# A change to a kernel

A Trainium2 kernel in raw Bass. Each change is traced through the code before it is run; then its result is given, and at the end why.

## The inputs

From the reference program:

~~~python
kernel_name = 'mk_recurrent_d4_jaxref_r8_c0a422'
~~~

The reference program's inputs, by name, type and shape:

~~~text
L0_attn_hidden_states: float32 [2, 1024, 128]
L0_attn_w_q: float32 [32, 128]
L0_attn_w_k: float32 [32, 128]
L0_attn_w_v: float32 [32, 128]
L0_attn_w_o: float32 [128, 32]
L0_attn_gate: float32 [1]
L0_attn_memory: float32 [32, 32]
L0_attn_memory_norm: float32 [32]
L0_ffn_cond: float32 [4, 512, 64]
L0_ffn_mask: float32 [4, 512]
L0_ffn_W_shared: float32 [128, 128]
L0_ffn_W_expert: float32 [128, 128]
L0_ffn_W_gate: float32 [128, 7]
L0_ffn_bias: float32 [128]
L1_attn_W_in: float32 [128, 512]
L1_attn_b_in: float32 [512]
L1_attn_W_xp: float32 [256, 64]
L1_attn_b_xp: float32 [64]
L1_attn_W_dt: float32 [256, 128]
L1_attn_b_dt: float32 [128]
L1_attn_W_out: float32 [256, 128]
L1_attn_b_out: float32 [128]
L1_attn_A_log: float32 [64]
L1_attn_D: float32 [128]
L1_ffn_norm_weight: float32 [128]
L1_ffn_router_w: float32 [8, 128]
L1_ffn_sw1: float32 [128, 512]
L1_ffn_sb1: float32 [512]
L1_ffn_sw2: float32 [512, 128]
L1_ffn_sb2: float32 [128]
L1_ffn_ew1: float32 [8, 128, 512]
L1_ffn_eb1: float32 [8, 512]
L1_ffn_ew2: float32 [8, 512, 128]
L1_ffn_eb2: float32 [8, 128]
L2_attn_w_G: float32 [8, 4, 128]
L2_attn_b_G: float32 [8, 4]
L2_attn_w_K: float32 [8, 64, 128]
L2_attn_w_V: float32 [8, 64, 128]
L2_attn_w_Q: float32 [8, 64, 128]
L2_attn_w_O: float32 [512, 128]
L2_attn_init_K_rec: float32 [4, 32, 64]
L2_attn_init_V_rec: float32 [4, 32, 64]
L2_ffn_W_r: float32 [128, 128]
L2_ffn_W_k: float32 [128, 128]
L2_ffn_W_v: float32 [128, 128]
L2_ffn_mu_r: float32 [128]
L2_ffn_mu_k: float32 [128]
L3_attn_w_qkv: float32 [192, 128]
L3_attn_w_out: float32 [128, 64]
L3_attn_b_out: float32 [128]
L3_ffn_router_w: float32 [16, 128]
L3_ffn_router_bias: float32 [16]
L3_ffn_up_proj: float32 [16, 128, 64]
L3_ffn_gate_proj: float32 [16, 128, 64]
L3_ffn_down_proj: float32 [16, 64, 128]
L3_ffn_sh_gate: float32 [128, 128]
L3_ffn_sh_up: float32 [128, 128]
L3_ffn_sh_down: float32 [128, 128]
~~~

## The kernel

This version passes the check below. Parts that the changes do not touch are left out, as marked.

~~~python
# ... lines 1 to 5 stand in the diff
ALU = mybir.AluOpType
ACT = mybir.ActivationFunctionType
AX = mybir.AxisListType
F32 = mybir.dt.float32
BF16 = mybir.dt.bfloat16
U32 = mybir.dt.uint32
B, T, D = 2, 1024, 128
P = 128
GT = 512
G = T // GT
# ... lines 16 to 19 left out
EPS = 1e-5
# ... lines 21 to 25 left out
HJ = H1 // P
NH, NE, L, DK = 8, 4, 32, 64
NB = T // L
GB = GT // L
E3, H3 = 16, 64
EP3 = E3 // 2
# ... lines 32 to 37 stand in the diff
         ("gate", 1)]
SMALL0 = [("mem", DM + 1), ("wo", D)]
PACK1 = [("win", 512), ("wdt", 2 * D), ("wxp", 2 * ST), ("wout", 2 * D), ("rw", E1), ("sw1", H1), ("sw2", HJ * D)]
BIAS1 = [("bin", 4), ("bdt", 1), ("bout", 1), ("dskip", 1), ("wn", 1), ("sb1", HJ), ("sb2", 1), ("eb1", E1 * HJ)]
# ... lines 42 to 46 left out
CONST = [("ident", P), ("center", P), ("mean", P), ("causal", P), ("ones", P), ("iota", E3)]
CONSTB = [("ident", P), ("above", P), ("sel_q", P), ("cage", NE * 2 * L), ("sel_p", EP3 * P), ("sel_e", NE),
          ("sel_he", NH * NE)]
def constants():
    k = np.arange(P)
    eye = np.eye(P, dtype=np.float32)
    c = dict(ident=eye, center=eye - np.float32(1 / D), mean=np.full((P, P), 1 / D, np.float32),
# ... lines 54 to 65 left out
    return (np.concatenate([c[n].astype(np.float32) for n, _ in CONST], 1),
            np.concatenate([b[n].astype(mybir.dt.np(BF16)) for n, _ in CONSTB], 1))
def columns(pack):
    at, out = 0, {}
# ... lines 70 to 73 left out
class Steps:
    def __init__(self, sem, reached):
        self.sem, self.count, self.reached = sem, 0, reached
    def step(self, *milestone, by=1):
        self.count += by
        if milestone:
            self.reached[milestone] = (self.sem.name, self.count)
        return self.sem, by
def four_layers(nc, known, x_in, cf, cb, p0, s0, p1, b1, s1, eb2, ew1, ew2, p2, bg, p3, wout3, out):
    reached = {}
    with ExitStack() as ctx:
        def sb(name, shape, dt=F32):
            return ctx.enter_context(nc.sbuf_tensor(name, shape, dt))
        sems = {}
        def sem(name):
            sems[name] = ctx.enter_context(nc.semaphore(name))
            return sems[name]
        def at(*milestone):
            name, value = known.get(milestone, ("next_x", 16))
            return sems[name], value
        def packed(tile, pack):
            where, _ = columns(pack)
# ... lines 96 to 109 left out
        W1 = packed(w1t, PACK1) | packed(w1b, BIAS1)
# ... lines 111 to 113 left out
        K, KB = packed(const, CONST), packed(constb, CONSTB)
        ident = K["ident"]
        center = K["center"]
        mean = K["mean"]
# ... lines 118 to 133 left out
        x0 = sb("x0", [P, T])
# ... lines 135 to 137 left out
        xn = [xn_a[:, 1:T + 1], xn_b[:, :], xn_a[:, 1:T + 1], xn_b[:, :]]
        sq = sb("sq", [P, 2, GT])
        rs = sb("rs", [P, 2, GT])
# ... lines 141 to 167 left out
        s1out = take([GT])
# ... lines 169 to 248 left out
        s3h = take([GT])
# ... lines 250 to 255 left out
        assert max(ends) <= ROOM, ends
        bank = [ctx.enter_context(nc.psum_tensor(f"bank{i}", [P, GT], F32)) for i in range(8)]
# ... lines 258 to 263 stand in the diff
        def gs(g):
            return slice(g * GT, (g + 1) * GT)
        def cs(c):
            return slice(c * CT, (c + 1) * CT)
        with nc.Block() as block:
            @block.sync
            def _(sp):
                xv = x_in.rearrange("b p t -> (b p) t")
                for name, pieces in (
                        ("first", ((const[:], cf), (x0[:], xv[0:P]), (w0t[:], p0), (w0s[:], s0), (w1b[:], b1),
                                   (w1s[:], s1), (w_bg[:], bg))),
                        ("one", ((w1t[:], p1), (w_eb2[:], eb2))),
                        ("experts", ((w_ew1[:], ew1), (w_ew2[:], ew2))),
                        ("three", ((w3t[:], p3), (w_out3[:], wout3)))):
# ... lines 278 to 283 stand in the diff
                pool.dma_start(w2t[:], p2).then_inc(ready["two"], 16)
                for tile, v in ((xn_a, 0.0), (vtok0, 1.0), (logit, -3e38), (state, 0.0)):
                    nc.gpsimd.memset(tile[:], v).then_inc(*once.step())
                pool.wait_ge(once.sem, once.count)
            @block.vector
            def _(dve):
                dve.wait_ge(ready["first"], 16 * 7)
                v = once_v
                def done():
                    dve.wait_ge(v.sem, v.count)
                nc.vector.tensor_scalar(half0[:], W0["bias"], 0.5, None, ALU.mult).then_inc(*v.step())
                nc.vector.tensor_scalar(half1[:, 0:4], W1["bin"], 0.5, None, ALU.mult).then_inc(*v.step())
                nc.vector.tensor_scalar(half1[:, 4:5], W1["sb2"], 0.5, None, ALU.mult).then_inc(*v.step())
                nc.vector.tensor_scalar(neg_bg[:], w_bg[:], -1.0, None, ALU.mult).then_inc(*v.step())
                nc.vector.tensor_reduce(flag[:, 2:3], W0["mnorm"], AX.X, ALU.add).then_inc(*v.step())
                done()
                nc.vector.tensor_scalar(flag[:, 2:3], flag[:, 2:3], EPS_MEM, None, ALU.is_ge).then_inc(*v.step())
                dve.wait_ge(once_a.sem, 1)
                nc.vector.tensor_scalar(flag[:, 3:4], flag[:, 3:4], 1.0, None, ALU.add).then_inc(*v.step())
                done()
                nc.vector.reciprocal(flag[:, 3:4], flag[:, 3:4]).then_inc(*v.step())
                done()
                nc.vector.tensor_tensor(flag[:, 1:2], flag[:, 3:4], flag[:, 2:3], ALU.mult).then_inc(*v.step())
# ... lines 307 to 322 stand in the diff
                    ov = out.rearrange("b p t -> (b p) t")
                    sp.wait_ge(*at("x", 1, G - 1))
                    sp.dma_start(x0[:], xv[bass.ds((B - 1 - b) * P, P)]).then_inc(next_x, 16)
                    for g in range(G):
                        sp.wait_ge(*at("x out", g))
                        sp.dma_start(ov[bass.ds(b * P, P), gs(g)], x[:, gs(g)]).then_inc(stores, 16)
                    sp.wait_ge(stores, 16 * G)
                    sp.wait_ge(next_x, 16)
                @block.tensor
                def _(pe):
                    now = [0]
                    growing = set()
                    def step(*m):
                        growing.discard(m)
                        return prog["tensor", now[0]].step(*m)
                    def fresh(ring, *job):
                        while True:
                            i = rings[ring][turn[ring] % 4]
                            turn[ring] += 1
                            if owner.get(i) not in growing:
                                break
                        if job[0] in ("ff", "s", "o3"):
                            growing.add(job)
                        if i in owner:
                            pe.wait_ge(*at(*owner[i], "read"))
                        owner[i] = job
                        reached[job + ("bank",)] = i
                        return bank[i]
# ... lines 351 to 358 stand in the diff
                        pe.wait_ge(*at("sq", l, g))
                        mm(fresh("quick", "var", l, g)[:], mean[:], sq[:, g]).then_inc(*step("var", l, g))
                    def head(l, g):
                        norm(l, g)
# ... lines 363 to 369 stand in the diff
                        for c in range(C):
                            i = mm(o[:, c * KVG:(c + 1) * KVG], xg[:, cs(c)], W0["wkvg"])
                        i.then_inc(*step("kvg0", g))
                        ff = fresh("slow", "ff", 0, g)
                        mm(ff[:], W0["wsh"], xg, stop=False)
# ... lines 375 to 379 left out
                        o = fresh("slow", "kv0", g)
# ... lines 381 to 394 left out
                        for c in range(C):
                            i = mm(ff[:, cs(c)], ysc[:, g, c], ident[:], start=False, stop=c == C - 1)
                        i.then_inc(*step("ff", 0, g))
# ... lines 398 to 415 left out
                        o = fresh("slow", "s", 0, g)
                        pe.wait_ge(*at("comb0", g))
                        mm(o[:], S0["wo"], comb0[:, g]).then_inc(*step("s", 0, g))
                    def layer1(g):
                        xg = xn[1][:, gs(g)]
                        o = fresh("quick", "rt1", g)
                        pe.wait_ge(*at("nm", g))
                        for c in range(C):
                            t = slice(g * GT + c * CT, g * GT + (c + 1) * CT)
                            i = mm(o[:, c * E1:(c + 1) * E1], nm[:, t], W1["rw"])
                        i.then_inc(*step("rt1", g))
# ... lines 427 to 433 stand in the diff
                            for j in range(HJ):
                                w = W1["sw1"][:, cs(j)] if e == E1 else w_ew1[:, e, cs(j)]
                                mm(fresh("quick", "h1", g, e, j)[:], w, nm[:, gs(g)]).then_inc(*step("h1", g, e, j))
                        def second(e):
                            h = hid[:, e % 2]
                            if e == E1:
                                pe.wait_ge(*at("hid", g, e, 2))
                                pe.wait_ge(*at("hid", g, e, 3))
                                for j in range(HJ):
                                    i = mm(ff[:], W1["sw2"][:, cs(j)], h[:, j], start=False, stop=False)
                                i.then_inc(*step("eo", g, e))
                                return
                            o = fresh("slow", "eo", g, e)
# ... lines 447 to 453 left out
                        first(0)
                        o = fresh("quick", "dt", g)
                        pe.wait_ge(*at("xi", g, 1))
                        for j in range(2):
                            i = mm(o[:], W1["wdt"][:, cs(j)], xi[:, j, gs(g)], start=j == 0, stop=j == 1)
                        i.then_inc(*step("dt", g))
                        o = fresh("quick", "bx", g)
                        for j in range(2):
                            i = mm(o[0:ST], W1["wxp"][:, j * ST:(j + 1) * ST], xi[:, j, gs(g)], start=j == 0,
# ... lines 463 to 468 stand in the diff
                        pe.wait_ge(*at("delta", g))
                        mm(o[0:ST], mean[:, 0:ST], dab[:]).then_inc(*step("md", g))
                        second(0)
                        first(2)
                        variance(*coming)
# ... lines 474 to 476 left out
                        mm(o[:], ones[:], states[:, gs(g)]).then_inc(*step("ss", g))
# ... lines 478 to 482 left out
                        first(3)
                        pe.wait_ge(*at("cbt_s", g))
                        mm(ff[:], w_eb2[:], cbt1[:, g], stop=False)
# ... lines 486 to 488 left out
                        for j in range(2):
                            i = mm(o[:], W1["wout"][:, cs(j)], xi[:, j, gs(g)], start=j == 0, stop=j == 1)
                        i.then_inc(*step("wo1", g))
                        for e in range(4, E1 + 1):
                            first(e)
# ... lines 494 to 498 left out
                        for c in range(C):
                            i = mm(ff[:, cs(c)], acc[:, c], ident[:], start=False, stop=c == C - 1)
                        i.then_inc(*step("ff", 1, g))
                    def gates(g):
                        if g == 0:
                            pe.wait_ge(ready["two"], 32)
                        pe.wait_ge(*at("xn", 2, g))
                        mm(fresh("quick", "gt", g)[0:32], W2["wg"], xn[2][:, gs(g)]).then_inc(*step("gt", g))
                    def layer2_rec(g):
                        xg = xn[2][:, gs(g)]
# ... lines 509 to 609 left out
                    def entry3(g):
                        xg = xn[3][:, gs(g)]
                        if g == 0:
                            pe.wait_ge(ready["three"], 32)
                        pe.wait_ge(*at("xn", 3, g))
# ... lines 615 to 625 left out
                    def layer3(g):
# ... lines 627 to 660 left out
                        def first(k):
# ... lines 662 to 665 left out
                        def weights(k):
                            o = fresh("slow", "cb3", g, k)
                            pe.wait_ge(*at("ct3_s", g))
                            mm(o[:], sel_p[:, k], ct3[:, g]).then_inc(*step("cbb3", g, k))
                        def second(k):
                            pe.wait_ge(*at("hh3", g, k))
                            w = W3["shd"] if k == EP3 else W3["down"][:, cs(k)]
                            i = mm(ff[:], w, hh3[:, k % 3], start=k == EP3, stop=k == EP3 - 1)
                            i.then_inc(*(step("ff", 3, g) if k == EP3 - 1 else step("dn3", g, k)))
                        units = [EP3] + list(range(EP3))
                        entry = entry3(1)
                        for i in range(len(units) + 2):
                            if i < len(units):
                                first(units[i])
                            if i == 2:
                                ob = fresh("slow", "o3", g)
                                ff = fresh("slow", "ff", 3, g)
                                o = fresh("slow", "ct3", g)
# ... lines 684 to 686 left out
                                    j = nc.tensor.transpose(ct_out[:, cs(c)], cb3[:, g * C + c], identb[:])
                                j.then_inc(*step("ct3", g))
                            if g == 0 and i == 1:
# ... lines 690 to 695 stand in the diff
                                turned(i // 2)
                            if 2 <= i <= len(units):
                                weights(units[i - 1])
# ... lines 699 to 702 left out
                            if 6 <= i and g == 0:
                                next(entry, None)
                            if i == len(units):
# ... lines 706 to 708 left out
                                    j = nc.tensor.transpose(o[0:DK, cs(c)], ot3[:, g % 2, c], ident[:])
                                j.then_inc(*step("ob3", g))
# ... lines 711 to 723 stand in the diff
                        layer1(g)
                    now[0] = 2
                    for g in range(G):
# ... lines 727 to 729 left out
                    for g in range(G):
                        layer3(g)
                def psum(*job):
                    return bank[known.get(job + ("bank",), 0)]
                @block.scalar
                def _(act):
                    now = [0]
                    def step(*m):
                        return prog["scalar", now[0]].step(*m)
                    def after(*needs):
                        s = prog["scalar", now[0]]
                        if not s.count and now[0]:
                            s = prog["scalar", now[0] - 1]
                        if s.count:
                            act.wait_ge(s.sem, s.count)
                        for m in needs:
                            act.wait_ge(*at(*m))
# ... lines 747 to 753 stand in the diff
                        fn(called[:], mean[:, 0:1], ACT.Ln).then_inc(*step())
                        after(("var", l, g))
                        fn(rs[:, g], psum("var", l, g)[:], ACT.Ln, bias=EPS).then_inc(*step("var", l, g, "read"))
                        if l == 1:
                            fn(rs2[:], psum("var", l, g)[:], ACT.Ln, bias=EPS * EPS_RMS, scale=1 + EPS_RMS).then_inc(
                                *step())
                            reached[("var", l, g, "read")] = (s_now().sem.name, s_now().count)
                    def powers(l, g):
                        after()
                        fn(rs[:, g], rs[:, g], ACT.Exp, scale=-0.5).then_inc(*step("rs", l, g))
                        if l == 1:
                            fn(rs2[:], rs2[:], ACT.Exp, scale=-0.5).then_inc(*step("rs2", g))
                    def rsqrt(l, g):
                        logs(l, g)
                        powers(l, g)
                    def s_now():
                        return prog["scalar", now[0]]
                    def norm(l, g):
                        square(l, g)
                        rsqrt(l, g)
                    def gate(l, g, src, bias, *needs):
                        after(*needs, *([("x", l + 1, 0) if l < 3 else ("x out", 0)] if g else []))
                        fn(tz[:], src, ACT.Tanh, scale=0.5, bias=bias).then_inc(*step("tz", l, g))
                    def layer0(g):
                        after(("qk0", g))
                        qk = psum("qk0", g)[0:2 * DM]
                        fn(ek[:, g], qk, ACT.Relu, scale=-1.0).then_inc(*step())
                        after()
                        fn(ek[:, g], ek[:, g], ACT.Exp, scale=-1.0).then_inc(*step("ek", g))
                        yield
                        after(("kvg0", g))
                        kv = psum("kvg0", g)[:, 0:C * KVG].rearrange("p (c k) -> p c k", k=KVG)
                        fn(vtok0[:, g * C:(g + 1) * C, 0:DM], kv[:, :, DM:2 * DM], ACT.Copy).then_inc(
                            *step("vtok0", g))
                        fn(et[:, g], kv[:, :, 0:DM], ACT.Relu, scale=-1.0).then_inc(*step())
                        after()
                        fn(et[:, g], et[:, g], ACT.Exp, scale=-1.0).then_inc(*step("et", g))
                        yield
                        after(("gdiff", g))
                        fn(gw[:, g * C:(g + 1) * C, 1], gw[:, g * C:(g + 1) * C, 0], ACT.Exp).then_inc(
                            *step("gexp", g))
                        yield
                        after(("ff", 0, g))
                        fn(tz0[:, g], psum("ff", 0, g)[:], ACT.Tanh, scale=0.5, bias=half0[:]).then_inc(*step("tz", 0, g))
                        yield
                        after(("ct0", g))
                        fn(comb0[:, g], psum("ct0", g)[0:DM], ACT.Copy).then_inc(*step("comb0", g))
                        reached[("ct0", g, "read")] = reached[("comb0", g)]
                    def layer1(g):
                        def relus(e):
                            for j in range(1, HJ, 2):
# ... lines 805 to 810 left out
                                bias = W1["sb1"][:, j:j + 1] if e == E1 else W1["eb1"][:, e * HJ + j:e * HJ + j + 1]
                                fn(hid[:, e % 2, j], psum("h1", g, e, j)[:], ACT.Relu, bias=bias).then_inc(
# ... lines 813 to 815 left out
                        fn(pr[:, g * C:(g + 1) * C], psum("rt1", g)[:, 0:C * E1].rearrange(
                            "p (c k) -> p c k", k=E1), ACT.Exp, scale=-1.0).then_inc(*step("rt1", g, "read"))
                        for j in range(4):
                            after(("xr", g, j), *([("tx1", g, j - 2)] if j >= 2 else [("tx1", 0, j + 2)] if g else []))
                            fn(tx[:, j % 2], psum("xr", g, j)[:], ACT.Tanh, scale=0.5,
                               bias=half1[:, j:j + 1]).then_inc(*step("tx", g, j))
                        relus(0)
                        after(("dt", g))
                        fn(dab[:], psum("dt", g)[:], ACT.Abs, bias=W1["bdt"]).then_inc(*step("dabs", g))
                        after()
                        fn(dab[:], dab[:], ACT.Exp, scale=-1.0).then_inc(*step())
                        after()
                        fn(dab[:], dab[:], ACT.Ln, bias=1.0).then_inc(*step("dab", g))
                        after(("bx", g))
                        fn(bx[:, gs(g)], psum("bx", g)[0:ST], ACT.Identity, bias=S1["bxp"]).then_inc(
                            *step("bx", g, "read"))
                        fn(xd[:], xn[1][:, gs(g)], ACT.Identity, bias=W1["bout"], scale=W1["dskip"]).then_inc(
# ... lines 833 to 837 left out
                        fn(decay[:, gs(g)], psum("md", g)[0:ST], ACT.Exp, scale=neg_a[:]).then_inc(
# ... lines 839 to 853 left out
                    def gates(g):
                        after(("gt", g), *([("g3", 0)] if g else []))
                        fn(gfm[:, 0], psum("gt", g)[0:32], ACT.Exp, scale=-1.0, bias=neg_bg[:]).then_inc(
                            *step("gt", g, "read"))
                    def layer2_rec(g):
                        if g == 0:
                            after(("x", 2, 1))
                        def query(j):
                            after(("q2", g, j), *([("s2", 0, GB - 1)] if g else []))
                            for half in range(2):
                                fn(qf[:, :, 2 * j + half], psum("q2", g, j)[half * 64:half * 64 + 64].rearrange(
                                    "p (l q) -> p l q", q=L), ACT.Copy, scale=DK ** -0.5).then_inc(*step("qf", g, j))
                            reached[("q2", g, j, "read")] = reached[("qf", g, j)]
                        def decays(e):
                            after(("ga", g, e), *([("rec", 0, NE - 1)] if g else []))
                            fn(abc[:, e, :, 1:L + 1],
                               psum("ga", g, e)[:].rearrange("p (l c) -> p l c", c=L), ACT.Relu, scale=-1.0,
                               bias=1.0).then_inc(*step("abc", g, e))
# ... lines 872 to 891 left out
                    def layer2_att(g):
                        after(("r2", g))
                        fn(tr[:], psum("r2", g)[:], ACT.Tanh, scale=0.5).then_inc(*step("r2", g, "read"))
# ... lines 895 to 897 left out
                        fn(kr[:], kr[:], ACT.Square).then_inc(*step("kr", g))
# ... lines 899 to 904 left out
                        def probs(l):
# ... lines 906 to 911 left out
                            for hg in range(2):
                                fn(prob[:, l % 4, hg], psum("s2", g, l)[:, hg * 256:hg * 256 + 256], ACT.Exp,
                                   bias=smx[:, l % 4, hg:hg + 1],
# ... lines 915 to 926 left out
                        for l in range(GB + 4):
                            if l == 6:
                                after(("of", g), *([("x", 3, 0)] if g else []))
                                fn(tz[:], of[:], ACT.Tanh, scale=0.25).then_inc(*step("tz", 2, g))
# ... lines 931 to 938 left out
                    def entry3(g):
                        after(("qk3", g), *([("gkv", 1, NE * NH - 1)] if g == 0 else []))
                        fn(q3[:, gs(g)], psum("qk3", g)[0:DK], ACT.Copy, scale=DK ** -0.5).then_inc(*step())
                        fn(k3[:, gs(g)], psum("qk3", g)[DK:P], ACT.Copy).then_inc(*step("k3", g))
# ... lines 943 to 949 left out
                        fn(w3s[:, g * C:(g + 1) * C, 1], w3s[:, g * C:(g + 1) * C, 0], ACT.Exp).then_inc(
                            *step("gexp3", g))
                    def layer3(g):
                        def probs(c):
# ... lines 954 to 959 left out
                            for k in range(halves):
                                keys = min(GT, (n + 1) * CT - k * GT)
                                fn(p3b[:, n % 2, k * GT:k * GT + keys], psum("s3", n, k)[:, 0:keys], ACT.Exp,
                                   bias=sm3[:, n, 0:1], accum_out=sm3[:, n, 1 + k:2 + k]).then_inc(
# ... lines 964 to 974 left out
                        units = [EP3] + list(range(EP3))
# ... lines 976 to 978 left out
                        for i in range(len(units) + 2):
                            if i < len(units):
# ... lines 981 to 987 left out
                                fn(tg3[:, i % 2], psum("gate3", g, k)[:], ACT.Tanh, scale=0.5).then_inc(
# ... lines 989 to 993 left out
                                reached[("ct3", g, "read")] = reached[("ct3_s", g)]
                            if g == 0 and i == 1:
# ... lines 996 to 1001 stand in the diff
                                turned(i // 2)
                            if i >= 7 and g == 0:
                                next(ahead, None)
                            if i == len(units):
                                after(("ob3", g))
# ... lines 1007 to 1018 stand in the diff
                    now[0] = 2
                    for g in range(G):
# ... lines 1021 to 1023 left out
                    for g in range(G):
                        layer3(g)
                @block.vector
                def _(dve):
                    now = [0]
                    v = nc.vector
                    def step(*m):
                        return prog["vector", now[0]].step(*m)
                    def after(*needs):
                        s = prog["vector", now[0]]
                        if not s.count and now[0]:
                            s = prog["vector", now[0] - 1]
                        if s.count:
                            dve.wait_ge(s.sem, s.count)
                        for m in needs:
                            dve.wait_ge(*at(*m))
                    def norm(l, g):
                        after(("rs", l, g), *([("x", l, g)] if l else []))
                        v.tensor_tensor(xn[l][:, gs(g)], psum("xc", l, g)[:], rs[:, g], ALU.mult).then_inc(
                            *step("xn", l, g))
                        reached[("xc", l, g, "read")] = reached[("xn", l, g)]
                        if l == 1:
                            dve.wait_ge(*at("rs2", g))
                            v.scalar_tensor_tensor(nm[:, gs(g)], psum("xc", l, g)[:], W1["wn"], rs2[:], ALU.mult,
                                                   ALU.mult).then_inc(*step("nm", g))
                            reached[("xc", l, g, "read")] = reached[("nm", g)]
                    def add_up(l, g):
                        after()
                        v.tensor_tensor(x[:, gs(g)], (x if l else x0)[:, gs(g)], hz[:], ALU.add).then_inc(
                            *step(*(("x", l + 1, g) if l < 3 else ("x out", g))))
                    def finish(l, g, gated, scale):
                        after(("s", l, g))
                        v.scalar_tensor_tensor(hz[:], psum("s", l, g)[:], scale, gated, ALU.mult, ALU.mult).then_inc(
                            *step("s", l, g, "read"))
                        add_up(l, g)
                    def merge(l, g, half_s, bias):
                        after(("ff", l, g), ("tz", l, g))
                        v.scalar_tensor_tensor(hz[:], psum("ff", l, g)[:], bias, half_s, ALU.add, ALU.mult).then_inc(
                            *step("ff", l, g, "read"))
                        after()
                        v.scalar_tensor_tensor(hz[:], tz[:], 1.0, hz[:], ALU.add, ALU.mult).then_inc(*step())
                        add_up(l, g)
                    def layer0(g):
# ... lines 1067 to 1130 left out
                        v.tensor_scalar(gz0[:, g], psum("ff", 0, g)[:], W0["bias"], 0.5, ALU.add, ALU.mult).then_inc(
# ... lines 1132 to 1181 left out
                    def layer1(g):
                        def inner(j):
                            after(("tx1", g, j), *([("zp", 0)] if g and j >= 2 else []))
                            dst = xi[:, j, gs(g)] if j < 2 else sr[:, j - 2]
                            v.scalar_tensor_tensor(dst, psum("xr", g, j)[:], W1["bin"][:, j:j + 1], hx[:, j % 2], ALU.add,
                                                   ALU.mult).then_inc(*step("xi", g, j))
                            reached[("xr", g, j, "read")] = reached[("xi", g, j)]
                        def relus(e):
                            for j in range(0, HJ, 2):
# ... lines 1191 to 1196 left out
                                bias = W1["sb1"][:, j:j + 1] if e == E1 else W1["eb1"][:, e * HJ + j:e * HJ + j + 1]
                                v.tensor_scalar(hid[:, e % 2, j], psum("h1", g, e, j)[:], bias, 0.0, ALU.add,
# ... lines 1199 to 1211 left out
                        routing = route1(g)
                        for j in range(4):
                            inner(j)
# ... lines 1215 to 1220 stand in the diff
                            *step("dt", g, "read"))
                        relus(1)
                        after(("dab", g))
                        v.tensor_tensor(dab[:], dab[:], dpos[:], ALU.add).then_inc(*step("delta", g))
                        for _ in routing:
                            pass
                        after(("decay", g), ("bx", g, "read"))
                        v.tensor_tensor_scan(states[:, gs(g)], decay[:, gs(g)], bx[:, gs(g)],
# ... lines 1229 to 1233 left out
                        norm(*((1, 1) if g == 0 else (2, 0)))
                        relus(3)
                        after(("wo1", g), ("ssum", g))
                        v.tensor_tensor(s1out[:], psum("wo1", g)[:], ssum[:], ALU.mult).then_inc(
                            *step("wo1", g, "read"))
                        after(("xd", g))
                        v.tensor_tensor(s1out[:], s1out[:], xd[:], ALU.add).then_inc(*step())
                        after()
                        v.tensor_scalar(s1out[:], s1out[:], 0.5, None, ALU.mult).then_inc(*step("s", 1, g))
                        ahead = gates(0)
                        if g:
                            dve.wait_ge(ready["two"], 32)
                        for e in range(4, E1 + 1):
                            weigh(e - 2)
                            relus(e)
                            if g:
                                next(ahead, None)
                                next(ahead, None)
                                if e == E1:
# ... lines 1253 to 1259 stand in the diff
                        v.tensor_copy(rec[:, 0, 1:L + 1], init).then_inc(*step())
                        v.tensor_copy(rec[:, 1:NB + 1, 0], init).then_inc(*step())
# ... lines 1262 to 1285 left out
                    def shift(g):
                        after(*([("v2", 0)] if g else []))
                        now_, before = xn[2][:, gs(g)], xn_a[:, g * GT:(g + 1) * GT]
# ... lines 1289 to 1306 left out
                    def layer2_rec(g):
                        side = shift(g)
                        for n in range(NE * NH):
# ... lines 1310 to 1321 left out
                            v.tensor_tensor(xs[:, n % 3], psum("gb", g, n)[:], xn[2][:, gs(g)], ALU.mult).then_inc(
# ... lines 1323 to 1332 left out
                    def layer2_att(g):
# ... lines 1334 to 1355 left out
                        if g:
                            dve.wait_ge(ready["three"], 32)
                        for l in range(GB + 7):
                            if l >= 8 if g == 0 else l in (6, 7) or l >= 10:
                                next(ahead, None)
                            if l < GB:
                                maxima(l)
                            if 4 <= l <= 8:
                                next(side, None)
# ... lines 1365 to 1369 left out
                    def route3(g):
# ... lines 1371 to 1399 left out
                        yield
                        after()
# ... lines 1402 to 1407 stand in the diff
                            halves = (n + 4) // 4
                            for k in range(halves):
# ... lines 1410 to 1430 left out
                        def inner(i, k):
# ... lines 1432 to 1440 left out
                            elif g:
                                needs.append(("ff", 3, 0))
# ... lines 1443 to 1451 left out
                            reached[("cb3", g, k, "read")] = reached[("hh3", g, k)]
                        units = [EP3] + list(range(EP3))
# ... lines 1454 to 1466 stand in the diff
                                scaled()
                            if 2 <= i <= len(units):
                                weigh(units[i - 1])
                            for _ in range(ROUTE3_STEPS[g].get(i, 0)):
                                next(routing, None)
# ... lines 1472 to 1481 stand in the diff
                    for g in range(G):
                        layer1(g)
                    now[0] = 2
                    for g in range(G):
# ... lines 1486 to 1488 left out
                    for g in range(G):
                        layer3(g)
                @block.gpsimd
                def _(pool):
                    now = [1]
                    def step(*m):
                        return prog["gpsimd", now[0]].step(*m)
                    for g in range(G):
                        for j in range(4):
                            pool.wait_ge(*at("tx", g, j))
                            if j >= 2:
                                pool.wait_ge(*at("xi", g, j - 2))
                            elif g:
                                pool.wait_ge(*at("xi", 0, j + 2))
                            nc.gpsimd.tensor_scalar(hx[:, j % 2], tx[:, j % 2], 1.0, 0.5, ALU.add, ALU.mult).then_inc(
                                *step("tx1", g, j))
                        pool.wait_ge(*at("xi", g, 3))
                        pool.wait_ge(*at("bx", g))
                        nc.gpsimd.tensor_tensor(xi[:, 0, gs(g)], xi[:, 0, gs(g)], sr[:, 0], ALU.mult).then_inc(
                            *step())
                        nc.gpsimd.tensor_tensor(xi[:, 1, gs(g)], xi[:, 1, gs(g)], sr[:, 1], ALU.mult).then_inc(
                            *step("z", g))
                        reached[("zp", g)] = reached[("z", g)]
                    now[0] = 2
                    for g in range(G):
                        for l in range(GB):
                            pool.wait_ge(*at("rc2", g, l))
                            nc.gpsimd.tensor_tensor(prob[:, l % 4], prob[:, l % 4],
                                                    smx[:, l % 4, 4:6].rearrange("p (a b) -> p a b", b=1).to_broadcast(
                                                        [P, 2, 4 * 2 * L]), ALU.mult).then_inc(*step("prob", g, l))
            nc.all_engine_barrier()
            for name, s in sems.items():
                if not name.startswith(("once", "loaded")):
# ... lines 1522 to 1524 left out
def kernel(**inputs):
# ... lines 1526 to 1574 left out
    _, known = build({})
    nc, _ = build(known)
    r = run(nc, [given], core_ids=[0])
    return np.ascontiguousarray(r.results[0]["out_x"].transpose(0, 2, 1))
~~~

## The check

Each version is built for the chip and then run in the instruction-level simulator with its race detector on. The run must end, and the outputs must be finite and agree with the reference within bounds. A version can fail by a data race, a semaphore race, a deadlock, NaN or inf, wrong values, a read of memory that it has not written, or a refusal by the build. The simulator fills memory that was never written with NaN and refuses most reads of bytes that still belong to an earlier tile. The race detector takes semaphore waits and drains, with what follows from them, as order. Queue order serves between TensorE's matmuls and transposes, except in the row-tile case below; on another engine it does not order a compute instruction's write after an earlier compute instruction's read, whatever the distance. It also counts as data races, when nothing orders them, two engines on one PSUM bank and 32-partition quadrant, reads included; two matmuls from different row tiles of one tiling mode into one bank and quadrant; and two Pool instructions in which different Q7 cores both read or both write the same 16 partitions, the cores being counted from each operand's start partition. A wait on an engine's compute instruction covers its earlier compute instructions. Most reads of SBUF or PSUM bytes last written under another tensor's name are refused, padding included.

## Change 1, to the kernel above

~~~diff
--- before.py
+++ after.py
@@ -1,5 +1,4 @@
 from contextlib import ExitStack
-from itertools import zip_longest
 import numpy as np
 import concourse.bass as bass
 from concourse import mybir
@@ -32,6 +31,8 @@
 NEG = -1e30
 VT_JOBS = [[range(0, 8), range(8, 16), range(16, 17)], [range(17, 25), range(25, 33)]]
 ROUTE3_STEPS = [{6: 1, 7: 1, 9: 2, 10: 3}, {0: 3, 1: 4}]
+NORM0 = {3: 0, 6: 1}
+LAG = 2
 HID_UNDER = 4096
 ROOM = 24200
 PACK0 = [("wqk", 2 * DM), ("wkvg", KVG), ("wsh", D), ("wex", D), ("bias", 1), ("mnorm", DM),
@@ -258,6 +259,7 @@
         ready = {n: sem(f"loaded_{n}") for n in ("first", "one", "experts", "two", "three")}
         next_x, stores = sem("next_x"), sem("stores")
         once = Steps(sem("once"), reached)
+        once_p = Steps(sem("once_tensor"), reached)
         once_v, once_a = Steps(sem("once_vector"), reached), Steps(sem("once_scalar"), reached)
         prog = {(e, l): Steps(sem(f"l{l}_{e}"), reached) for l in range(4)
                 for e in ("tensor", "vector", "scalar", "gpsimd")}
@@ -278,6 +280,16 @@
                     for dst, src in pieces:
                         sp.dma_start(dst, src).then_inc(ready[name], 16)
                 sp.wait_ge(ready["first"], 16 * 7)
+            @block.tensor
+            def _(pe):
+                pe.wait_ge(ready["first"], 16 * 7)
+                for g in range(G):
+                    nc.tensor.matmul(bank[g][:], center[:], x0[:, gs(g)], start=True, stop=True).then_inc(
+                        *once_p.step("first xc", g))
+                for g in range(G):
+                    pe.wait_ge(*at("first sq", g))
+                    nc.tensor.matmul(bank[G + g][:], mean[:], sq[:, g], start=True, stop=True).then_inc(
+                        *once_p.step("first var", g))
             @block.gpsimd
             def _(pool):
                 pool.dma_start(constb[:], cb).then_inc(ready["two"], 16)
@@ -307,16 +319,37 @@
                 nc.vector.tensor_scalar(flag[:, 0:1], flag[:, 3:4], -1.0, 1.0, ALU.mult, ALU.add).then_inc(*v.step())
                 dve.wait_ge(once_a.sem, 2)
                 nc.vector.tensor_scalar(neg_a[:], neg_a[:], -1.0, None, ALU.mult).then_inc(*v.step())
+                dve.wait_ge(once.sem, 4)
+                for g in range(G):
+                    dve.wait_ge(*at("first rs", g))
+                    nc.vector.tensor_tensor(xn[0][:, gs(g)], bank[g][:], rs[:, g], ALU.mult).then_inc(*v.step())
             @block.scalar
             def _(act):
                 act.wait_ge(ready["first"], 16 * 7)
                 nc.scalar.activation(flag[:, 3:4], W0["gate"], ACT.Exp, scale=-1.0).then_inc(*once_a.step())
                 nc.scalar.activation(neg_a[:], S1["alog"], ACT.Exp).then_inc(*once_a.step())
+                for g in range(G):
+                    act.wait_ge(*at("first xc", g))
+                    nc.scalar.activation(sq[:, g], bank[g][:], ACT.Square).then_inc(*once_a.step("first sq", g))
+                for g in range(G):
+                    act.wait_ge(*at("first var", g))
+                    nc.scalar.activation(rs[:, g], bank[G + g][:], ACT.Ln, bias=EPS).then_inc(*once_a.step())
+                for g in range(G):
+                    act.wait_ge(once_a.sem, once_a.count)
+                    nc.scalar.activation(rs[:, g], rs[:, g], ACT.Exp, scale=-0.5).then_inc(*once_a.step("first rs", g))
         with nc.Fori(0, B) as b:
             with nc.Block(no_gpsimd_drain=True) as block:
                 rings = {"quick": [0, 1, 2, 3], "slow": [4, 5, 6, 7]}
                 turn = {"quick": 0, "slow": 0}
                 owner = {}
+                def staggered(layer):
+                    left, k = {g: layer(g) for g in range(G)}, 0
+                    while left:
+                        for g in list(left):
+                            if k >= LAG * g and next(left[g], "end") == "end":
+                                del left[g]
+                        yield k
+                        k += 1
                 @block.sync
                 def _(sp):
                     xv = x_in.rearrange("b p t -> (b p) t")
@@ -351,8 +384,7 @@
                     def mm(o, lhsT, rhs, start=True, stop=True):
                         return nc.tensor.matmul(o, lhsT, rhs, start=start, stop=stop, skip_group_check=True)
                     def norm(l, g):
-                        if l:
-                            pe.wait_ge(*at("x", l, g))
+                        pe.wait_ge(*at("x", l, g) if l else (next_x, 16))
                         src = x if l else x0
                         mm(fresh("slow", "xc", l, g)[:], center[:], src[:, gs(g)]).then_inc(*step("xc", l, g))
                     def variance(l, g):
@@ -363,7 +395,6 @@
                         variance(l, g)
                     def layer0(g):
                         xg = xn[0][:, gs(g)]
-                        pe.wait_ge(*at("xn", 0, g))
                         o = fresh("quick", "qk0", g)
                         mm(o[0:2 * DM], W0["wqk"], xg).then_inc(*step("qk0", g))
                         o = fresh("quick", "kvg0", g)
@@ -427,7 +458,6 @@
                         pe.wait_ge(*at("xn", 1, g))
                         for j in range(4):
                             mm(fresh("quick", "xr", g, j)[:], W1["win"][:, cs(j)], xg).then_inc(*step("xr", g, j))
-                        ff = fresh("slow", "ff", 1, g)
                         if g == 0:
                             pe.wait_ge(ready["experts"], 32)
                         def first(e):
@@ -463,6 +493,7 @@
                                    stop=j == 1)
                         i.then_inc(*step("bx", g))
                         first(1)
+                        ff = fresh("slow", "ff", 1, g)
                         coming = (1, 1) if g == 0 else (2, 0)
                         norm(*coming)
                         o = fresh("quick", "md", g)
@@ -690,6 +721,10 @@
                                 norm(3, 1)
                             if g == 0 and i == 3:
                                 variance(3, 1)
+                            if g == 1 and i in NORM0:
+                                norm(0, NORM0[i])
+                            if g == 1 and i - 1 in NORM0:
+                                variance(0, NORM0[i - 1])
                             if i % 2 == 0 and i // 2 < C:
                                 score(i // 2)
                             if i % 2 == 1 and i // 2 < C:
@@ -711,13 +746,11 @@
                                 o = fresh("slow", "s", 3, g)
                                 pe.wait_ge(*at("o3_s", g))
                                 mm(o[:], w_out3[:], o3[:, g]).then_inc(*step("s", 3, g))
-                    for g in range(G):
-                        norm(0, g)
-                    for g in range(G):
-                        variance(0, g)
-                    for _ in zip_longest(*[layer0(g) for g in range(G)]):
-                        pass
-                    head(1, 0)
+                    for k in staggered(layer0):
+                        if k == 6:
+                            norm(1, 0)
+                        if k == 7:
+                            variance(1, 0)
                     now[0] = 1
                     pe.wait_ge(ready["one"], 32)
                     for g in range(G):
@@ -747,7 +780,7 @@
                     def fn(o, i, f, bias=0.0, scale=1.0, **kw):
                         return nc.scalar.activation(o, i, f, bias=bias, scale=scale, **kw)
                     def square(l, g):
-                        after(("xc", l, g), *([("xn", l - 1, g)] if l else []))
+                        after(("xc", l, g), *([("xn", (l - 1) % 4, g)] if l != 1 else []))
                         fn(sq[:, g], psum("xc", l, g)[:], ACT.Square).then_inc(*step("sq", l, g))
                     def logs(l, g):
                         after()
@@ -996,6 +1029,10 @@
                                 square(3, 1)
                             if g == 0 and i == 3:
                                 rsqrt(3, 1)
+                            if g == 1 and i in NORM0:
+                                square(0, NORM0[i])
+                            if g == 1 and i - 1 in NORM0:
+                                rsqrt(0, NORM0[i - 1])
                             if i % 2 == 0 and i // 2 < C:
                                 probs(i // 2)
                             if i % 2 == 1 and i // 2 < C:
@@ -1007,12 +1044,10 @@
                                 fn(o3[:, g], psum("ob3", g)[0:DK], ACT.Copy).then_inc(*step("o3_s", g))
                                 reached[("ob3", g, "read")] = reached[("o3_s", g)]
                         gate(3, g, psum("ff", 3, g)[:], 0.0, ("ff", 3, g))
-                    for stage in (square, logs, powers):
-                        for g in range(G):
-                            stage(0, g)
-                    for _ in zip_longest(*[layer0(g) for g in range(G)]):
-                        pass
-                    norm(1, 0)
+                    for k in staggered(layer0):
+                        if k == 5:
+                            square(1, 0)
+                    rsqrt(1, 0)
                     now[0] = 1
                     for g in range(G):
                         layer1(g)
@@ -1215,6 +1250,8 @@
                             if j < 3:
                                 next(routing)
                         relus(0)
+                        if g:
+                            merge(1, 0, s1out[:], W1["sb2"])
                         next(routing)
                         after(("dabs", g))
                         v.tensor_scalar(dpos[:], psum("dt", g)[:], W1["bdt"], 0.0, ALU.add, ALU.max).then_inc(
@@ -1253,7 +1290,8 @@
                                     for _ in ahead:
                                         pass
                         weigh(E1 - 1)
-                        merge(1, g, s1out[:], W1["sb2"])
+                        if g:
+                            merge(1, g, s1out[:], W1["sb2"])
                     def chains():
                         after(("s", 1, 1))
                         init = W2["init"].rearrange("p (l e) -> p l e", e=NE)
@@ -1402,6 +1440,13 @@
                         v.tensor_tensor(cb3[:, cc, 32:48], cr3[:, cc], cb3[:, cc, 16:32], ALU.subtract).then_inc(
                             *step("cb3", g))
                     routing = route3(1)
+                    def centered(l, g):
+                        after(("sq", l, g))
+                        v.tensor_copy(xn[l][:, gs(g)], psum("xc", l, g)[:]).then_inc(*step("xc", l, g, "read"))
+                    def scaled_norm(l, g):
+                        after(("rs", l, g))
+                        v.tensor_tensor(xn[l][:, gs(g)], xn[l][:, gs(g)], rs[:, g], ALU.mult).then_inc(
+                            *step("xn", l, g))
                     def layer3(g):
                         def maxima(c):
                             n = g * C + c
@@ -1454,13 +1499,16 @@
                         for i in range(len(units) + 2):
                             if i < len(units):
                                 inner(i, units[i])
+                            if i == 0 and g:
+                                merge(3, 0, s3h[:], 0.0)
                             if i == 1 and g == 0:
-                                after(("sq", 3, 1))
-                                v.tensor_copy(xn[3][:, gs(1)], psum("xc", 3, 1)[:]).then_inc(*step("xc", 3, 1, "read"))
+                                centered(3, 1)
                             if i == 5 and g == 0:
-                                after(("rs", 3, 1))
-                                v.tensor_tensor(xn[3][:, gs(1)], xn[3][:, gs(1)], rs[:, 1], ALU.mult).then_inc(
-                                    *step("xn", 3, 1))
+                                scaled_norm(3, 1)
+                            if g == 1 and i in NORM0:
+                                centered(0, NORM0[i])
+                            if g == 1 and i - 2 in NORM0:
+                                scaled_norm(0, NORM0[i - 2])
                             if i % 2 == 0 and i // 2 < C:
                                 maxima(i // 2)
                             if i == len(units):
@@ -1472,10 +1520,9 @@
                         after(("s", 3, g))
                         v.tensor_scalar(s3h[:], psum("s", 3, g)[:], W3["bout"], 0.5, ALU.add, ALU.mult).then_inc(
                             *step("s", 3, g, "read"))
-                        merge(3, g, s3h[:], 0.0)
-                    for g in range(G):
-                        norm(0, g)
-                    for _ in zip_longest(*[layer0(g) for g in range(G)]):
+                        if g:
+                            merge(3, g, s3h[:], 0.0)
+                    for _ in staggered(layer0):
                         pass
                     norm(1, 0)
                     now[0] = 1
~~~

### Trace

1. Hunks in order.
- Import of `zip_longest` goes; `NORM0 = {3: 0, 6: 1}`, `LAG = 2` and semaphore `once_tensor` come.
- First block: PE writes banks 0, 1 (centre) and 2, 3 (variance); ACT writes `sq`, `rs`; Vector writes `xn[0]`.
- `staggered` replaces `zip_longest` on three engines.
- PE `norm` for l = 0 waits `(next_x, 16)`; `layer0` loses its `xn` wait; `ff` of layer 1 is allocated after `first(1)`.
- Layer 3, g = 1 gains norm 0 of the next batch on PE, ACT and Vector.
- PE layer 1 norm moves to k = 6 and 7, ACT `square(1, 0)` to k = 5; `square` changes its wait.
- Vector `merge(1, 0)` and `merge(3, 0)` move into the g = 1 pass.

2. Names in the first block. `once_p.step("first xc", g)` stores `("first xc", g)`, and `at` looks up the same tuple. Its default, `sems["next_x"]`, is created before the block. Names starting with `once` are excluded from the clearing loop, and these waits run once only. No new SBUF tile appears.

3. First block data. PE waits 16*7, which covers const and `x0` among seven DMAs. For g = 0: bank0 (count 1), ACT Square (`once_a` 3), PE bank2 (count 3), ACT Ln (5). Before the first Exp, ACT waits count 6, so both Ln are complete; Exp gives 7, then 8. Vector reads bank0 only after 7. ACT read bank0 at 3, before the variance matmul that leads to 7, so those reads are ordered. Bank3 is written after `first sq` 1 and read after its `first var`. Could Vector's write of `xn_a` meet the Pool memset? `dve.wait_ge(once.sem, 4)` needs all four memsets. PE writes PSUM from fp32 SBUF operands, and Vector takes one PSUM input: legal.

4. First trip of the loop: PE reads `xn[0]` with no wait. The writes belong to the previous `nc.Block()`, or on later trips lie before `nc.all_engine_barrier()`. `half0` crosses that first boundary in the same way, Vector to ACT. The order rests on the block exit draining Vector; `no_gpsimd_drain=True` on the other block points to drains as the default. Ring banks 0 to 3 restart with an empty `owner` across the same boundary.

5. Next batch's `x0`. SP waits `x, 1, 1`, so Vector's `add_up(0, g)` reads are past, then loads row (1 - b) and increments `next_x` by 16. PE waits the full 16 before norm 0; the Trainium skill's DMA page says only the full count means all data landed. SP also waits 16 before the clearing, so the DMA cannot increment a cleared semaphore. On b = 1 the result is unused and harmless.

6. Does anything wait for a milestone now at the end of the iteration? `xn, 0, g` is reached in layer 3. PE's wait is removed, and `square(1, g)` no longer asks for it. `square(0, g)` asks for `xn, 3, g`, protecting `rs`. `sq` and `rs` reused by layer 1 were last read before the barrier. Unprinted lines of `layer0` cannot be tested for such a wait.

7. Overwriting `xn_a` in layer 3. `xn[2]` shares the tensor; PE read it in layer 2. `centered(0, g)` waits `sq, 0, g`, which follows `xc, 0, g`, issued by PE after those reads, so they are covered. Layer 3 itself uses `xn_b`. Column 0 stays zero, since `xn[0]` begins at column 1.

8. Slow ring for layer 3, g = 1. At i = 2: ob, ff, ct3 and a weight bank occupy a, b, c, d; a and b are growing. At i = 3 xc 0 takes c, whose reader `ct3_s` is ACT's at i = 2; the weights take d, whose read belongs to round 2. At i = 4 c is needed again: its read is `centered(0, 0)`, Vector i = 3, after ACT square i = 3. No cycle. `NORM0` at 6 repeats this; variance falls at 7 and scaling at 8, within i up to 10. Vector reads xc after `sq`, so ACT and Vector do not share the bank at once.

9. Quick ring at i = 4. Variance follows `first` and precedes the score. ACT reads var in `rsqrt` before `probs`, and Vector does `inner` before `maxima`. If `first` takes two quick banks and the score two, five allocations wrap onto one read by `inner(4)`, already due.

10. Staggered layer 0. ACT's printed stages are ek, et, gexp, tz0, comb0: for g = 1 at k = 2 to 6. `square(1, 0)` sits at k = 5, before comb0 of g = 1. PE issues xc 1 0 at k = 6, after stage 4 of g = 1. Would PE wait there for comb0 of g = 1? That would be a cycle. If `s` is stage 5, PE reaches it for g = 0 at k = 5, making `x, 1, 0` possible for k = 6, and for g = 1 at k = 7, after xc is issued. Variance at k = 7 then exists too, and ACT waits for it only after comb0. The PE yields are left out; the printed constants agree with that arrangement, so a cycle is not established.

11. `merge(1, 0)` delayed. Vector first runs `inner` and `relus(0)` of g = 1. Could `relus(0)` overwrite `hid[:, 0]` while PE still reads it for g = 0? It needs the new `h1`, issued after all of PE's g = 0 work; the wait covers that. `s1out` is rewritten only at wo1 of g = 1, later on Vector. PE's slow `ff` now follows `first(1)`; if its bank belongs to ff 1 0, the read comes from this merge, which needs nothing later from PE. `x, 2, 0` precedes Vector norm (2, 0) and is waited for by PE norm and ACT gate (1, 1). The last merge still runs under `if g`.

12. `merge(3, 0)` at i = 0 follows `inner(0)`. PE allocates new slow banks among the printed lines from i = 2, so they may safely wait for its ff read. The rings of `first(k)` are left out. `s3h` is rewritten only at the end of g = 1, and gate (3, 1) waits `x out, 0` before touching `tz`. SP waits the same milestone for the store.

13. Weighing. No printed line gives a race or wrong data. The remaining exposure is a wait cycle in the hidden stages of layer 0 or hidden bank rings of layer 3. The riskiest new access is the overwrite of `xn_a` in layer 3, closed by `after(("sq", l, g))`. The forecast is a pass, with deadlock as the main alternative.

Verdict before the run: it passes the check (chance of passing: 74 in 100).

### Result

The version passed the check.

## Why change 1 passed

A near version deadlocked:

~~~text
DeadlockException: Deadlock detected!
simulate(): machine quiescent with 10 timeline(s) still parked — deadlock:
  Core 0: DVE waits for PE, PE waits for ACT, ACT waits for DVE.
  The program has branches, so an instruction said to be still to come may never run.
  Core 0: DVE is stuck at I-3176 (TensorScalarPtr, kernel.py:1091): l0_tensor (Sem111) is 18 and must be >= 20. PE I-191 (Matmult, kernel.py:385) adds 1 on each pass of its loop, and PE is stuck in that loop at I-296; 19 more instructions would add to it.
[cut]
~~~

From that version to this one:

~~~diff
--- before.py
+++ after.py
@@ -459,5 +459,4 @@
                         for j in range(4):
                             mm(fresh("quick", "xr", g, j)[:], W1["win"][:, cs(j)], xg).then_inc(*step("xr", g, j))
-                        ff = fresh("slow", "ff", 1, g)
                         if g == 0:
                             pe.wait_ge(ready["experts"], 32)
@@ -495,4 +494,5 @@
                         i.then_inc(*step("bx", g))
                         first(1)
+                        ff = fresh("slow", "ff", 1, g)
                         coming = (1, 1) if g == 0 else (2, 0)
                         norm(*coming)
@@ -781,5 +781,5 @@
                         return nc.scalar.activation(o, i, f, bias=bias, scale=scale, **kw)
                     def square(l, g):
-                        after(("xc", l, g), *([("xn", l - 1, g)] if l else []))
+                        after(("xc", l, g), *([("xn", (l - 1) % 4, g)] if l != 1 else []))
                         fn(sq[:, g], psum("xc", l, g)[:], ACT.Square).then_inc(*step("sq", l, g))
                     def logs(l, g):
~~~

The easiest place to break was ACT's `square`. The change moves the writes of `xn[0]` in the loop to `centered(0, g)` and `scaled_norm(0, g)` in layer 3, and `("xn", 0, g)` is now reached only in `scaled_norm(0, g)`, on Vector, for the next batch. `square(1, 0)` still runs at k = 5 of layer 0. The line that keeps it right is `*([("xn", (l - 1) % 4, g)] if l != 1 else [])`. It asks for nothing extra at l = 1. At l = 0 it asks for `("xn", 3, g)`, so `rs` is not rewritten before its layer 3 reader.

The near version has `("xn", l - 1, g)` there. ACT at `square(1, 0)` then waits for Vector's layer 3, behind layer 0 in Vector's own order. The message matches: ACT waits for DVE, PE for ACT, and DVE sits in layer 0 with `l0_tensor` at 18 of 20. PE's stop is likely the wait for `sq` 1 0 in `variance(1, 0)` at k = 7, which `square(1, 0)` would give; the message names no milestone. The deciding rule comes from the code: an engine issues in program order, so a wait for a milestone behind the waiter's own dependants never ends.

The other difference, `ff` before `first(0)`, could close a second cycle with the delayed `merge(1, 0)` if the banks coincide; not run.

On a chip. No chip run of this version is shown, and a pass in the simulator leaves that open.

The trace in hindsight. Step 6 decided it: it asks what still waits for a milestone moved to the end of the iteration, and finds that `square(1, g)` no longer does. Step 11 also checks the later `ff` against the delayed merge. Recounting agrees: `once_a` 3 to 8, `once_p` 3 for bank 2, ACT stages of g = 1 at k = 2 to 6, i up to 10, scaling at 5 and 8.



Step 4 rested on an inferred drain at block exit, step 9 on unprinted bank counts of `first` and score, step 10 on the left-out PE yields, and step 12 on the left-out rings. The pass settles those doubts for the simulator only. Step 13 ranked the `xn_a` overwrite first, while the near run showed the `xn` wait to be the closer danger.

To carry over. When a software-pipelining change moves a producer to the end of a loop body for the next trip, list every wait on its milestone and check that none is issued earlier in the same trip. Then check that the buffers the dropped waits protected are still ordered, here `sq` and `rs` by the barrier and by the new wait on `("xn", 3, g)`.
